# A change to a kernel

A Trainium2 kernel in raw Bass. Each change is traced through the code before it is run; then its result is given, and at the end why.

## The inputs

From the reference program:

~~~python
kernel_name = 'mk_decoder_preln_d2_seqx_r8_989d7f'
~~~

The reference program's inputs, by name, type and shape:

~~~text
x: float32 [64, 64, 128]
ctx_1024: float32 [64, 64, 128]
L0_attn_Wq: float32 [128, 128]
L0_attn_Wk: float32 [128, 128]
L0_attn_Wv: float32 [128, 128]
L0_attn_Wbeta: float32 [128, 4]
L0_attn_Wo: float32 [128, 128]
L0_attn_g_norm: float32 [32]
L0_xattn_Wq: float32 [128, 128]
L0_xattn_Wk: float32 [128, 128]
L0_xattn_Wv: float32 [128, 128]
L0_xattn_Wo: float32 [128, 128]
L0_ffn_Wqkv: float32 [6, 128, 3072]
L0_ffn_q_scale: float32 [6, 64]
L0_ffn_k_scale: float32 [6, 64]
L0_ffn_Wo: float32 [6, 1024, 128]
L0_ffn_ln_g: float32 [6, 128]
L0_ffn_ln_b: float32 [6, 128]
L0_ffn_W1: float32 [6, 128, 682]
L0_ffn_b1: float32 [6, 682]
L0_ffn_W2: float32 [6, 341, 128]
L0_ffn_b2: float32 [6, 128]
L1_attn_Wq: float32 [128, 128]
L1_attn_bq: float32 [128]
L1_attn_Wk: float32 [128, 128]
L1_attn_bk: float32 [128]
L1_attn_Wv: float32 [128, 128]
L1_attn_bv: float32 [128]
L1_attn_Wo: float32 [128, 128]
L1_attn_bo: float32 [128]
L1_xattn_Wi_w: float32 [8, 384]
L1_xattn_Wi_b: float32 [8]
L1_xattn_Wf_w: float32 [8, 384]
L1_xattn_Wf_b: float32 [8]
L1_xattn_gn_w: float32 [128]
L1_xattn_gn_b: float32 [128]
L1_ffn_gate: float32 [128, 16]
L1_ffn_W1: float32 [16, 128, 256]
L1_ffn_b1: float32 [16, 256]
L1_ffn_W2: float32 [16, 256, 128]
L1_ffn_b2: float32 [16, 128]
~~~

## The kernel

This version passes the check below. Parts that the changes do not touch are left out, as marked.

~~~python
from contextlib import ExitStack
import numpy as np
import concourse.bass as bass
from concourse import mybir
F32 = mybir.dt.float32
U32 = mybir.dt.uint32
BF = mybir.dt.bfloat16
ALU = mybir.AluOpType
ACT = mybir.ActivationFunctionType
AX = mybir.AxisListType.X
NT = 32
DEPTH = 6
DI = 341
BLK = [(0, 128), (128, 128), (256, 85)]
NEG = -2.0 ** 100
def shape_constants():
    c = {}
    i = np.arange(128)
    b, s = i // 64, i % 64
    same = b[:, None] == b[None, :]
    c["ident"] = np.eye(128)
    sh = np.zeros((128, 128))
# ... lines 23 to 34 left out
    c["id32"] = np.tile(np.eye(32), (4, 1))
# ... lines 36 to 53 left out
    c["rotc"] = np.tile(np.concatenate([cq, ck], 1), (2, 1))
    c["rots"] = np.tile(np.concatenate([sq, sk], 1), (2, 1))
# ... lines 56 to 59 left out
    c["iota"] = np.tile(np.arange(16.0), (128, 1))
    return {k: np.ascontiguousarray(v, dtype=np.float32) for k, v in c.items()}
MARKS = {}
ENG = ("pe", "act", "dve", "pool")
AB_ORDER = {
# ... lines 65 to 70 left out
DE_ORDER = {
# ... lines 72 to 87 left out
EXPERTS = "ABCDEFGHIJKLMNOP"
C_ORDER = {
# ... lines 90 to 97 left out
NORM = ("d1", "d2", "d3", "d", "d4")
# ... lines 99 to 106 left out
SLOT = {"ab": 12.999, "c": 11.246, "de": 24.357}
BEGIN = {
# ... lines 109 to 112 left out
EMPTIED = {
# ... lines 114 to 120 left out
AB_EMPTIED = {
# ... lines 122 to 127 left out
AB_PAIRS = ("G", "s", "u")
DE_EMPTIED = {
# ... lines 130 to 136 left out
DE_PAIRS = ("s", "G", "u")
class Unit:
    def __init__(self, kind, stage, ring, base, **at):
        self.kind, self.stage, self.ring = kind, stage, ring
        self.base = dict(base)
        self.marks = MARKS[kind + "f" if at.get("last") or at.get("l") == 0 and kind == "C1" else kind]
        self.count = dict.fromkeys(ENG, 0)
        self.at = at
        for e in ENG:
            base[e] += len(self.marks[e])
    def on(self, e, mark):
        return f"{self.stage}_{e}{self.ring}", self.base[e] + self.marks[e].index(mark) + 1
    def name(self, e, mark, sems):
        assert self.marks[e][self.count[e]] == mark, (self.kind, e, mark, self.marks[e][self.count[e]])
        self.count[e] += 1
        return sems[f"{self.stage}_{e}{self.ring}"]
# ... lines 153 to 155 left out
    def __init__(self, eng, sems):
        self.eng, self.sems, self.got = eng, sems, {}
    def wait_ge(self, name, value):
        if self.got.get(name, 0) < value:
            self.eng.wait_ge(self.sems[name], value)
            self.got[name] = value
def ring_units(kinds, stage, rings):
    base = [dict.fromkeys(ENG, 0) for _ in range(rings)]
    out, before = [], [None] * rings
    for n, k in enumerate(kinds):
        if k is None:
            out.append(None)
            continue
        u = Unit(k[0], stage, n % rings, base[n % rings], **k[1])
        u.prev = before[n % rings]
        before[n % rings] = u
        out.append(u)
    return out
def build(nc, din, out, stages=("A", "B", "C", "D", "E", "F"), depth=DEPTH):
    with ExitStack() as ctx:
        def sb(name, shape, dt=F32):
            return ctx.enter_context(nc.sbuf_tensor(name, shape, dt))
        PS = [ctx.enter_context(nc.psum_tensor(f"ps{p}", [128, 1024], F32)) for p in range(4)]
        bank = [PS[i // 2][:, 512 * (i % 2):512 * (i % 2) + 512] for i in range(8)]
# ... lines 180 to 182 left out
        OF = 8192
        O1, O2, OQS = OF, OF + 682, OF + 1066
        WB = sb("WB", [128, OF + 1066 + 128])
        SETS = {
            "a": ("ident", "WA", "lev", "id32", "upd64", "WoA", "gA"),
            "b": ("XWq", "XWk", "XWv", "XWo", "causm", "hm8"),
            "c": ("shift", "bandm", "rotc", "rots", "lng", "lnb", "b1"),
            "d": ("upd", "id64", "hm16", "half", "caus01", "iota", "D_W", "D_b", "D_Wo", "D_bo", "E_W", "E_b", "E_gw", "E_gb", "F_gate", "F_b1", "F_b2"),
        }
        T = {n: sb("t_" + n, list(din[n].shape)) for names in SETS.values() for n in names}
        ident = T["ident"]
        halfn = sb("halfn", [128, 8])
        woA = sb("woA", [128, 128])
        rc = sb("rc", [128, 2, 2, 64])
        rs = sb("rs", [128, 2, 2, 64])
        XS = sb("XS", [128, 4, 128])
        BIG = sb("BIG", [128, 25600])
        BUF = [BIG[:, 6400 * p:6400 * p + 6400] for p in range(4)]
# ... lines 201 to 209 left out
        def bc_mid(ap, n):
            return ap.unsqueeze(1).broadcast_to([ap.shape[0], n, ap.shape[1]])
        def bc(ap, n):
            return ap.unsqueeze(2).broadcast_to([ap.shape[0], ap.shape[1], n])
        def g64(ap):
            return ap.rearrange("p (g j) -> p g j", j=64)
        def v64(ap):
            return ap.rearrange("p (h d) -> p h d", d=64)
        def h3(ap):
            return ap.rearrange("p (h d) -> p h d", d=32)
        AB = ring_units([("AB", dict(t=t)) for t in range(NT)] if "A" in stages else [], "ab", 8)
# ... lines 221 to 229 left out
        CC = ring_units(kinds, "c", 12)
        uC1 = {(u.at["l"], u.at["t"]): u for u in CC if u and u.kind == "C1"}
        uC2 = {(u.at["l"], u.at["g"]): u for u in CC if u and u.kind == "C2"}
        DE = ring_units([("DE", dict(t=t)) for t in range(NT)] if "D" in stages else [], "de", 8)
        last1, last2 = uC1.get((depth - 1, NT - 1)), uC2.get((depth - 1, 7))
        def unit(seq, n):
            return seq[n] if 0 <= n < len(seq) else None
        def x_in(t):
            return f"x{t // 4}", 16
        def c1_x(t, stage):
            got = x_in(t)
            if AB:
                got = AB[t].on("dve", "y")
            if "C" < stage and uC2:
                got = uC2[(depth - 1, t // 4)].on("dve", "x")
            if "D" < stage and DE:
                got = DE[t].on("dve", "xP")
            return got
        def after_one(u):
            return [AB[29 + 2 * u.at["t"]].on("pe", "w")] if AB and u.at["l"] == 0 and u.at["t"] < 2 else []
        def after_two(u):
            if not AB or u.at["l"] or u.at["t"] > 2:
                return []
            return [[AB[31].on("pe", "w"), AB[30].on("pe", "y")], [AB[30].on("pe", "y"), AB[31].on("pe", "y")], [AB[31].on("pe", "y")]][u.at["t"]]
# ... lines 254 to 256 left out
        sems = {n: ctx.enter_context(nc.semaphore("s_" + n)) for n in names}
        block = ctx.enter_context(nc.Block())
        def qkv_free(l):
            return [uC1[(l, NT - 1)].on("pe", "o")]
        def ab_bufs(u):
            b, t = Tiles(), u.at["t"]
            one = BIG[:, 3200 * (t % 4):3200 * (t % 4) + 3200]
            two = BIG[:, 12800 + 3712 * (t % 3):16512 + 3712 * (t % 3)]
            b.xnA, b.xA, b.SQ, b.QKB, b.R = one[:, 0:128], one[:, 128:256], one[:, 256:512], one[:, 512:896], one[:, 896:1024]
            b.TT, b.QM, b.AT, b.CX, b.BT = one[:, 1024:1408], one[:, 1408:1664], one[:, 1664:1792], one[:, 1792:1920], one[:, 1920:2432]
            b.E, b.D, b.X, b.Z, b.W = (one[:, 2432 + 128 * i:2560 + 128 * i] for i in range(5))
            b.ON, b.oT = b.xnA, b.xA
            b.xnB, b.xc, b.On, b.OT = two[:, 0:128], two[:, 128:384], two[:, 3456:3584], two[:, 3584:3712]
            b.k4, b.qT = two[:, 384:896], two[:, 896:1024]
            b.P, b.PT = ([two[:, 1408 + 1024 * n + 512 * i:1920 + 1024 * n + 512 * i] for i in range(2)] for n in range(2))
            b.V9, b.sm, b.st, b.mv = V9[t % 4], sm_[t % 8], st_[t % 8], mv_[t % 8]
            return b
        def before(u, k):
            n = NT * u.at["l"] + u.at["t"] - k
            return uC1[(n // NT, n % NT)] if n >= 0 else None
        def c_bufs(u, h):
            b, n = Tiles(), 2 * (NT * u.at["l"] + u.at["t"]) + int(h)
            one = BIG[:, 2560 * (n % 4):2560 * (n % 4) + 2560]
            two = BIG[:, 10240 + 2048 * (n % 6):12288 + 2048 * (n % 6)]
            b.T1, b.T2, b.sq = one[:, 0:1024], one[:, 1024:2048], one[:, 2048:2560]
            b.qT, b.kT, b.VV, b.P = (two[:, 512 * i:512 * i + 512] for i in range(4))
            b.PT, b.OT = b.qT, b.kT
            return b
        def c_OT(u):
            n = 2 * (NT * u.at["l"] + u.at["t"]) % 6
            two = BIG[:, 10240 + 2048 * n:14336 + 2048 * n].rearrange("p (f c) -> p f c", f=2)
            return two[:, :, 512:1024].rearrange("p f (g c) -> p f g c", c=128)
        def c_xT(u):
            c = 25088 + 128 * (u.at["t"] % 4)
            return BIG[:, c:c + 128]
        def c2_bufs():
            b, buf = Tiles(), BIG[:, 22528:25088]
            b.xn, b.xT, b.hT = buf[:, 0:512], buf[:, 512:1024], buf[:, 1024:2560]
            return b
        def de_bufs(u):
# ... lines 297 to 300 left out
            b.xn1, b.xT1, b.qk, b.sq, b.qn = one[:, 0:128], one[:, 128:256], one[:, 256:512], one[:, 512:768], one[:, 768:1024]
            b.k4, b.qT, b.On, b.oT = one[:, 1024:1536], one[:, 1536:1664], one[:, 3712:3840], one[:, 3840:3968]
            b.P, b.PT = ([one[:, 1664 + 1024 * n + 512 * i:2176 + 1024 * n + 512 * i] for i in range(2)] for n in range(2))
            b.xn2, b.xc, b.k2 = two[:, 0:128], two[:, 128:384], two[:, 384:640]
# ... lines 305 to 310 left out
        def schedule(e):
            due = []
            for seq, order, stage in ((AB, AB_ORDER, "ab"), (CC, C_ORDER, "c"), (DE, DE_ORDER, "de")):
                items = [(o[:-1], int(o[-1])) for o in order[e].split()]
                for n in range(len(seq) + 10):
                    for j, (ph, lag) in enumerate(items):
                        u = unit(seq, n - lag)
                        if u and stage == "c" and (u.kind[1] != ph[0] or ph[1:] in NORM and u.at["l"]):
                            continue
                        if u:
                            due.append((BEGIN[stage][e] + SLOT[stage] * (n + j / len(items)), u, ph[1:] if stage == "c" else ph))
            return [d[1:] for d in sorted(due, key=lambda d: d[0])]
# ... lines 323 to 326 left out
        def take(u, ph, marks, wide, banks):
            nonlocal turn
            turn += turn % wide
            u.bank[ph], u.after[ph] = turn % banks, ()
            for i in range(wide):
                u.after[ph] += full[(turn + i) % banks]
                full[(turn + i) % banks] = tuple((u, *m.split()) for m in marks)
            turn += wide
# ... lines 335 to 356 left out
        AB_READS = {"R": "J", "Q": "J", "q": "D", "d1": "b1", "d2": "b2", "d3": "b3", "d4": "b4", "U": "V", "N": "O", "w": "w",
                    "s0": "s", "s1": "s", "r": "u", "n": "u", "y": "y"}
        def twin(u, rows):
            return PS[u.bank["G"] // 2][rows, :].rearrange("p (k c) -> p k c", k=2)[:, :, 0:256].rearrange("p k (h c) -> p k h c", h=2)
        DE_READS = {"a": "J", "v": "J", "c0": "s", "c1": "s", "r": "u", "n": "u", "w": "w", "ge": "g", "cs": "cs", "md": "om",
# ... lines 362 to 364 left out
        def pair(u, c):
            return PS[u.bank["G"] // 2][:, :].rearrange("p (n c) -> p n c", n=2)[:, :, c:c + 256].rearrange("p n (g j) -> p n g j", j=64)
        def weighted(u):
            return PS[u.bank["u"] // 2][:, :].rearrange("p (n c) -> p n c", n=2)[:, :, 0:72].rearrange("p n (h d) -> p n h d", d=9)
        def program(ab, c1, c2, de, name):
            for u, ph in schedule(name):
                {"AB": ab, "C1": c1, "C2": c2, "DE": de}[u.kind](u, ph)
# ... lines 372 to 376 left out
            def consts(s):
                for n in SETS[s]:
                    eng.dma_start(T[n][:, :], din[n]).then_inc(sems["k_" + s], 16)
# ... lines 380 to 388 left out
            def attn_weights(l):
                b = 4096 * (l % 2)
                eng.dma_start(WB[:, b:b + 3072], din["Wqkv"][l]).then_inc(sems[f"wat{l % 2}"], 16)
                eng.dma_start(WB[:, b + 3072:b + 4096].rearrange("p (g n) -> p g n", g=8),
                              din["Wo"][l].rearrange("(g p) n -> p g n", p=128)).then_inc(sems[f"wat{l % 2}"], 16)
                if l:
                    w.wait_ge("rope", 6 * l)
                eng.dma_start(WB[:, OQS:OQS + 128], din["qs"][l]).then_inc(sems["wq"], 16)
            def ffn_weights(l):
                eng.dma_start(WB[:, O1:O1 + 682], din["W1"][l]).then_inc(sems["wf"], 16)
                eng.dma_start(WB[85:86, O2 + 256:O2 + 384], din["b2r"][l]).then_inc(sems["wf"], 16)
                for i, (r0, n) in enumerate(BLK):
                    eng.dma_start(WB[0:n, O2 + 128 * i:O2 + 128 * i + 128], din["W2"][l, r0:r0 + n, :]).then_inc(sems["wf"], 16)
            def shift(l, g):
                for i in range(4):
                    w.wait_ge(*uC1[(l, 4 * g + i)].on("dve", "o"))
                if g or l:
                    w.wait_ge(*uC2[(l, g - 1) if g else (l - 1, 7)].on("dve", "tr"))
                for r in (0, 64):
                    eng.dma_start(XS[r + 1:r + 64, :, 64:128], y_sb[r:r + 63, 4 * g:4 * g + 4, 64:128]).then_inc(sems["shift"], 16)
            def context(i):
                w.wait_ge(*uC2[(depth - 1, i)].on("dve", "x"))
                eng.dma_start(c_sb[:, 4 * i:4 * i + 4, :], cv[:, 4 * i:4 * i + 4, :]).then_inc(sems[f"c{i}"], 16)
            def expert_weights_1():
                eng.dma_start(WB[:, 0:4096].rearrange("p (e h) -> p e h", e=16),
                              din["F_W1"].rearrange("e d h -> d e h")).then_inc(sems["wm1"], 16)
            def expert_weights_2():
                for i in range(8):
                    eng.dma_start(WB[:, 4096 + 512 * i:4608 + 512 * i].rearrange("p (e k d) -> p e k d", e=2, k=2),
                                  din["F_W2"][2 * i:2 * i + 2].rearrange("e (k p) d -> p e k d", p=128)).then_inc(sems["wm2"], 16)
# ... lines 419 to 458 left out
        def _(te):
            w = Waits(te, sems)
            def mm(o, l, r, start=True, stop=True, check=True):
                return te.matmul(o, l, r, start=start, stop=stop, skip_group_check=not check)
            def tr(o, i):
                n = i.shape[0]
                return te.transpose(o, i, ident[0:n, 0:n])
            def blocks16(dst, lhs, rhs):
                for h in range(4):
                    c = slice(32 * h, 32 * h + 32)
                    for q in range(4):
                        r = slice(32 * q, 32 * q + 32)
                        o = mm(dst[r, c], lhs[r, c], rhs[r, c])
                return o
            def pe_ab(u, ph):
# ... lines 474 to 476 left out
                K = bank[u.bank.get(ph, 0)]
# ... lines 478 to 489 left out
                elif ph in ("G", "D"):
# ... lines 491 to 493 left out
                    qb, kT = b.TT[:, 0:256].rearrange("p (j c) -> p j c", j=2), b.TT[:, 256:384]
                    at = [(K2[h // 2], slice(32 * h, 32 * h + 32), 64 * ((h + half) % 2), 128 * (h % 2)) for h in range(4)]
                    for k, r, q, c in at:
                        mm(k[q:q + 64, c:c + 128].rearrange("p (j c) -> p j c", j=2), kT[r, q:q + 64], qb[r, :, q:q + 64])
                    for k, r, q, c in at:
                        o = mm(k[q + 32:q + 64, c + 64:c + 96], kT[r, q + 32:q + 64], qb[r, 1, q + 32:q + 64])
                elif ph[0] == "a":
                    n = int(ph[1])
                    w.wait_ge(*u.on("dve", f"t{n - 1}"))
                    w.wait_ge(*u.on("pool", "l"))
                    o = blocks16(K, b.BT[:, 128 * n - 128:128 * n], b.D)
                elif ph[0] == "b":
                    w.wait_ge(*u.on("act", "a" + ph[1]))
                    o = blocks16(K, b.E, b.X) if ph[1] < "4" else blocks16(K, b.X, b.E)
                elif ph == "Z":
                    w.wait_ge(*u.on("dve", "R"))
                    w.wait_ge(*u.on("dve", "d4"))
                    o = blocks16(K, b.E, b.R)
                elif ph == "W":
                    w.wait_ge(*u.on("act", "C"))
                    w.wait_ge(*u.on("act", "Z"))
                    for h in range(4):
                        c = slice(32 * h, 32 * h + 32)
                        for q in (0, 64):
                            o = mm(K[q + 32:q + 64, c], b.CX[q:q + 32, c], b.Z[q:q + 32, c])
                elif ph == "V":
                    w.wait_ge(*u.on("act", "W"))
                    for h in range(4):
                        c = slice(32 * h, 32 * h + 32)
                        for r in (slice(32, 64), slice(96, 128)):
                            o = mm(K[r, c], b.E[r, c], b.W[r, c])
                elif ph == "O":
                    w.wait_ge(*u.on("dve", "q"))
                    w.wait_ge(*u.on("dve", "U"))
                    for h in range(4):
                        c = slice(32 * h, 32 * h + 32)
                        for q in (slice(0, 64), slice(64, 128)):
                            o = mm(K[q, c], b.QM[q, 64 * h:64 * h + 64], b.Z[q, c])
                elif ph == "o":
                    w.wait_ge(*u.on("dve", "N"))
                    o = tr(K[:, 0:128], b.ON)
                elif ph == "w":
                    w.wait_ge(*u.on("act", "o"))
                    w.wait_ge("const", 3)
                    o = mm(K[:, 0:128], b.oT, woA[:, :])
                elif ph == "x":
                    w.wait_ge(f"c{t // 4}", 16)
                    tr(K[:, 128:256], c_sb[:, t, :])
                    w.wait_ge(*u.on("dve", "xn2"))
                    o = tr(K[:, 0:128], b.xnB)
                elif ph == "v":
                    w.wait_ge("k_b", 16 * len(SETS["b"]))
                    w.wait_ge(*u.on("act", "x"))
                    o = mm(K[:, 0:128], b.xc[:, 128:256], T["XWv"][:, :])
                elif ph == "q":
                    w.wait_ge("k_b", 16 * len(SETS["b"]))
                    w.wait_ge(*u.on("act", "x"))
                    mm(K[:, 0:128], T["XWq"][:, :], b.xc[:, 0:128])
                    o = mm(K[:, 128:256], T["XWk"][:, :], b.xc[:, 128:256])
                elif ph == "s":
                    w.wait_ge(*u.on("act", "q"))
                    o = scores(u.bank[ph], b.qT, b.k4, 512)
                elif ph[0] == "p":
                    w.wait_ge(*u.on("act", "e" + ph[1]))
                    for i in range(4):
                        o = tr(K[:, 128 * i:128 * i + 128], b.P[int(ph[1])][:, 128 * i:128 * i + 128])
                elif ph == "u":
                    for m in ("v", "p0", "p1"):
                        w.wait_ge(*u.on("act", m))
                    o = weighted16(u.bank[ph], b.PT, b.V9)
                elif ph == "t":
                    w.wait_ge(*u.on("dve", "n"))
                    o = tr(K[:, 0:128], b.On)
                elif ph == "y":
                    w.wait_ge(*u.on("act", "t"))
                    o = mm(K[:, 0:128], b.OT, T["XWo"][:, :])
                o.then_inc(u.name("pe", ph, sems), 1)
            def scores(k, qT, km, n):
                def half(a, bb):
                    return a[:, 0:n].rearrange("p (i b c) -> p i b c", b=2, c=64)[:, :, bb, :]
                for bb in range(2):
                    for g in range(4):
                        r, par = slice(32 * g, 32 * g + 32), 64 * (g % 2)
                        o = mm(half(bank[k + g // 2][par:par + 64, :], bb), qT[r, 64 * bb:64 * bb + 64], half(km[r, :], bb))
                return o
            def weighted16(k, PT, V):
                for j in range(8):
                    c = 128 * (j % 4) + 64 * (j // 4)
                    for n in range(2):
                        for bb in range(2):
                            q, r, v = slice(64 * bb, 64 * bb + 64), slice(64 * (bb ^ n), 64 * (bb ^ n) + 64), 72 * n + 9 * j
                            o = mm(bank[k + n][r, 9 * j:9 * j + 9], PT[n][q, c:c + 64], V[q, v:v + 9])
                return o
            def pe_bank(u, ph):
                for v, e, m in u.after[ph]:
                    w.wait_ge(*v.on(e, m))
                return bank[u.bank[ph]] if ph in u.bank else None
            def half(hf, par):
                return slice(64 * (par ^ hf), 64 * (par ^ hf) + 64)
            def prime(h):
                w.wait_ge("k_a", 16 * len(SETS["a"]))
                for v, e, m in primed[h]:
                    w.wait_ge(*v.on(e, m))
                for i in range(4):
                    o = mm(bank[6 + h][:, 128 * i:128 * i + 128], ident[:, :], ident[:, :], start=(i == 0), stop=(i == 3))
                o.then_inc(sems["prime"], 1)
            def pe_c1(u, ph):
                l, t, h = u.at["l"], u.at["t"], ph[-1]
                K, b = pe_bank(u, ph), c_bufs(u, int(h) if h in "01" else 0)
                if ph == "x":
                    w.wait_ge("const", 3)
                    if l + t == 0:
                        prime(0)
                        prime(1)
                    if l == 0:
                        w.wait_ge(*u.on("dve", "d4"))
                    else:
                        w.wait_ge(*uC2[(l - 1, t // 4)].on("dve", "o"))
                    tr(K[:, 0:128], y_sb[:, t, :]).then_inc(u.name("pe", ph, sems), 1)
                elif ph[0] in "qkv":
                    w.wait_ge(f"wat{l % 2}", 32 * (l // 2 + 1))
                    w.wait_ge(*u.on("act", "x"))
                    c = 4096 * (l % 2) + 1024 * "qkv".index(ph[0]) + 512 * int(h)
                    mm(K, c_xT(u), WB[:, c:c + 512]).then_inc(u.name("pe", ph, sems), 1)
                elif ph[0] in "ab":
                    w.wait_ge(*u.on("pool", "n" + h))
                    for i in range(4):
                        c = 512 * (ph[0] == "b") + 128 * i
                        o = tr(K[:, 128 * i:128 * i + 128], b.T1[:, c:c + 128])
                    o.then_inc(u.name("pe", ph, sems), 1)
                elif ph == "s":
                    for m in ("a0", "b0", "f0", "a1", "b1", "f1"):
                        w.wait_ge(*u.on("act", m))
                    for i in range(8):
                        for hf in range(2):
                            b, K = c_bufs(u, hf), bank[u.bank[f"s{hf}"]]
                            for par in range(2):
                                c, r = slice(64 * i, 64 * i + 64), slice(64 * par, 64 * par + 64)
                                o = mm(K[half(hf, par), c], b.qT[r, c], b.kT[r, c], start=False, stop=i == 7, check=False)
                    o.then_inc(u.name("pe", ph, sems), 1)
                elif ph[0] == "p":
                    w.wait_ge(*u.on("pool", "p" + h))
                    for i in range(4):
                        o = tr(K[:, 128 * i:128 * i + 128], b.P[:, 128 * i:128 * i + 128])
                    o.then_inc(u.name("pe", ph, sems), 1)
                elif ph == "y":
                    for m in ("p0", "v0", "p1", "v1"):
                        w.wait_ge(*u.on("act", m))
                    for hf in range(2):
                        b = c_bufs(u, hf)
                        for i in range(8):
                            hp, par = i // 2, i % 2
                            c, r = 256 * hf + 64 * hp, 128 * hp + half(hf, par).start
                            for bb in range(2):
                                q = slice(64 * bb, 64 * bb + 64)
                                o = mm(bank[u.bank[f"y{bb}"]][64 * par:64 * par + 64, c:c + 64],
                                       b.VV[q, 64 * i:64 * i + 64], b.PT[q, r:r + 64])
                    o.then_inc(u.name("pe", ph, sems), 1)
                elif ph == "o":
                    w.wait_ge(*u.on("act", "o0"))
                    w.wait_ge(*u.on("act", "o1"))
                    for hf in range(2):
                        b = c_bufs(u, hf)
                        for i in range(4):
                            c = 4096 * (l % 2) + 3072 + 512 * hf + 128 * i
                            o = mm(K[:, 0:128], b.OT[:, 128 * i:128 * i + 128], WB[:, c:c + 128], start=(hf + i == 0), stop=(hf + i == 4))
                    o.then_inc(u.name("pe", ph, sems), 1)
            def pe_c2(u, ph):
                l, g = u.at["l"], u.at["g"]
                K, b = pe_bank(u, ph), c2_bufs()
                if ph == "tr":
                    w.wait_ge(*u.on("dve", "tr"))
                    for i in range(4):
                        o = tr(K[:, 128 * i:128 * i + 128], b.xn[:, 128 * i:128 * i + 128])
                    o.then_inc(u.name("pe", ph, sems), 1)
                elif ph[0] in "ga":
                    r0, m = BLK[int(ph[1])]
                    w.wait_ge("wf", 80 * (l + 1))
                    w.wait_ge(*u.on("act", "tr"))
                    c = O1 + r0 + (DI if ph[0] == "g" else 0)
                    mm(K[0:m, :], WB[:, c:c + m], b.xT).then_inc(u.name("pe", ph, sems), 1)
                elif ph == "o":
                    for n in range(3):
                        w.wait_ge(*u.on("dve", f"a{n}"))
                    for i in range(4):
                        for n, (r0, m) in enumerate(BLK):
                            m += n == 2
                            o = mm(K[:, 128 * i:128 * i + 128], b.hT[0:m, 512 * n + 128 * i:512 * n + 128 * i + 128],
                                   WB[0:m, O2 + 128 * n:O2 + 128 * n + 128], start=(n == 0), stop=(n == 2))
                    o.then_inc(u.name("pe", ph, sems), 1)
            def pe_de(u, ph):
                t, b = u.at["t"], de_bufs(u)
                for v, e, m in u.after[ph]:
                    w.wait_ge(*v.on(e, m))
                K = bank[u.bank[ph]]
                if ph == "X1":
                    w.wait_ge("k_d", 16 * len(SETS["d"]))
                    w.wait_ge(*u.on("dve", "xn1"))
                    o = tr(K[:, 0:128], b.xn1)
                elif ph == "J":
                    w.wait_ge(*u.on("act", "X1"))
                    o = mm(K[:, 0:384], b.xT1, T["D_W"][:, :])
                elif ph == "T":
                    w.wait_ge(*u.on("dve", "qn"))
                    tr(K[:, 0:128], b.qn[:, 0:128])
                    o = tr(K[:, 128:256], b.qn[:, 128:256])
                elif ph == "s":
                    w.wait_ge(*u.on("act", "T"))
                    o = scores(u.bank[ph], b.qT, b.k4, 512)
                elif ph in ("p0", "p1"):
                    w.wait_ge(*u.on("pool", "m" + ph[1]))
                    for i in range(4):
                        o = tr(K[:, 128 * i:128 * i + 128], b.P[int(ph[1])][:, 128 * i:128 * i + 128])
                elif ph == "u":
                    w.wait_ge(*u.on("dve", "v"))
                    for m in ("p0", "p1"):
                        w.wait_ge(*u.on("act", m))
                    o = weighted16(u.bank[ph], b.PT, b.V9)
                elif ph == "t":
                    w.wait_ge(*u.on("dve", "n"))
                    o = tr(K[:, 0:128], b.On)
                elif ph == "w":
                    w.wait_ge(*u.on("act", "t"))
                    o = mm(K[:, 0:128], b.oT, T["D_Wo"][:, :])
                elif ph == "xc":
                    w.wait_ge(f"c{t // 4}", c_again)
                    tr(K[:, 128:256], c_sb[:, t, :])
                    w.wait_ge(*u.on("dve", "xn2"))
                    o = tr(K[:, 0:128], b.xn2)
                elif ph == "g":
                    w.wait_ge(*u.on("act", "xc"))
                    xT, cT = b.xc[:, 0:128], b.xc[:, 128:256]
                    mm(K[:, 0:16], xT, T["E_W"][:, 0:16], stop=False)
                    mm(K[:, 0:16], cT, T["E_W"][:, 16:32], start=False, stop=False)
                    o = mm(K[:, 0:16], cT, T["E_W"][:, 32:48], start=False)
                elif ph == "cs":
                    w.wait_ge(*u.on("dve", "ls"))
                    o = mm(K[:, 0:8], T["upd"][:, :], b.sm[:, 2, 8:16])
                elif ph == "G":
                    w.wait_ge(*u.on("pool", "gb"))
                    for n in range(2):
                        for i in range(2):
                            tr(bank[u.bank[ph] + n][:, 256 + 128 * i:384 + 128 * i], b.GB[:, 256 * n + 128 * i:256 * n + 128 * i + 128])
                    w.wait_ge(*u.on("act", "xc"))
                    o = scores(u.bank[ph], b.xc[:, 0:128], b.k2, 256)
                elif ph == "om":
                    w.wait_ge(*u.on("dve", "mm"))
                    for q in range(2):
                        o = mm(K[64 * q:64 * q + 64, 0:8], T["id64"][:, :], b.sm[:, 3, 8 + 8 * q:16 + 8 * q])
                elif ph == "ct":
                    w.wait_ge(*u.on("dve", "C"))
                    for i in range(4):
                        o = tr(K[:, 128 * i:128 * i + 128], b.C[:, 128 * i:128 * i + 128])
                elif ph == "av":
                    w.wait_ge(*u.on("act", "vc"))
                    w.wait_ge(*u.on("act", "ct"))
                    for h in range(8):
                        c = 256 * (h // 4) + 128 * (h % 2) + 64 * (h // 2 % 2)
                        for q in (slice(0, 64), slice(64, 128)):
                            o = mm(K[q, 17 * h:17 * h + 17], b.CT[q, c:c + 64], b.V17[q, 17 * h:17 * h + 17])
                elif ph == "X3":
                    w.wait_ge(*u.on("dve", "xn3"))
                    o = tr(K[:, 0:128], b.xn3)
                elif ph == "g3":
                    w.wait_ge(*u.on("act", "X3"))
                    o = mm(K[:, 0:16], b.xT3, T["F_gate"][:, :])
                elif ph == "gT":
                    w.wait_ge(*u.on("dve", "gg"))
                    o = tr(K[0:16, 0:128], b.M)
                elif ph == "b2":
                    w.wait_ge(*u.on("act", "gT"))
                    o = mm(K[:, 0:128], b.GT, T["F_b2"][0:16, :])
                elif ph[0] == "h":
                    c = 256 * EXPERTS.index(ph[1])
                    w.wait_ge("wm1", 16)
                    w.wait_ge(*u.on("act", "X3"))
                    mm(K[:, 0:128], WB[:, c:c + 128], b.xT3)
                    o = mm(K[:, 128:256], WB[:, c + 128:c + 256], b.xT3)
                elif ph[0] == "o":
                    e_ = EXPERTS.index(ph[1])
                    c = 4096 + 256 * e_
                    w.wait_ge("wm2", 128)
                    w.wait_ge(*u.on("act", "h" + ph[1]))
                    w.wait_ge(*u.on("act", "k" + ph[1]))
                    mm(K[:, 0:128], b.hid[e_ % 4][:, 0:128], WB[:, c:c + 128], stop=False)
                    o = mm(K[:, 0:128], b.hid[e_ % 4][:, 128:256], WB[:, c + 128:c + 256], start=False)
                o.then_inc(u.name("pe", ph, sems), 1)
            program(pe_ab, pe_c1, pe_c2, pe_de, "pe")
        @block.scalar
        def _(se):
            w = Waits(se, sems)
            def copy(o, i):
                return se.activation(o, i, ACT.Copy)
            def act(o, i, f, bias=None, scale=None):
                kw = {}
                if bias is not None:
                    kw["bias"] = bias
                if scale is not None:
                    kw["scale"] = scale
                return se.activation(o, i, f, **kw)
            loaded = [None]
            def table(name):
                if loaded[0] != name:
                    se.preload_act_table_set(name)
                    loaded[0] = name
            table("natural_log_exp_and_others")
            w.wait_ge("k_a", 16 * len(SETS["a"]))
            def restore(o, K):
                copy(o[0:64, :], K[0:64, 0:128])
                copy(o[64:128, 0:64], K[64:128, 64:128])
                return copy(o[64:128, 64:128], K[64:128, 0:64])
            def act_ab(u, ph):
                b, sm = ab_bufs(u), ab_bufs(u).sm
                K = bank[u.bank[{"j": "J", "C": "G", "D": "G"}.get(ph, ph)]] if ph[0] != "e" else None
                if ph[0] == "e":
                    w.wait_ge(*u.on("pool", "u" + ph[1]))
                    o = act(b.P[int(ph[1])], b.P[int(ph[1])], ACT.Exp)
                else:
                    w.wait_ge(*u.on("pe", {"j": "J", "C": "D"}.get(ph, ph)))
                if ph == "X":
                    o = copy(b.xA, K[:, 0:128])
                elif ph == "J":
                    o = act(b.SQ, K[:, 0:256], ACT.Square)
                elif ph == "j":
                    o = act(sm[:, 1, 0:4], K[:, 384:388], ACT.Exp, scale=-1.0)
                elif ph == "T":
                    o = copy(b.TT, K[:, 0:384])
                elif ph == "D":
                    o = copy(b.AT.rearrange("p (k h c) -> p k h c", k=2, h=2), twin(u, slice(None))[:, :, :, 64:96])
                elif ph == "C":
                    for q in (slice(0, 32), slice(64, 96)):
                        o = copy(b.CX[q, :].rearrange("p (k h c) -> p k h c", k=2, h=2), twin(u, q)[:, :, :, 96:128])
                elif ph[0] == "a":
                    o = copy(b.X, K[:, 0:128])
                elif ph == "Z":
                    o = copy(b.Z, K[:, 0:128])
                elif ph == "W":
                    for q in (slice(32, 64), slice(96, 128)):
                        o = copy(b.W[q, :], K[q, 0:128])
                elif ph == "O":
                    o = act(b.SQ[:, 0:128], K[:, 0:128], ACT.Square)
                elif ph == "o":
                    o = copy(b.oT, K[:, 0:128])
                elif ph == "x":
                    o = copy(b.xc, K[:, 0:256])
                elif ph == "v":
                    w.wait_ge("const", 2)
                    o = copy(b.V9[:, :].rearrange("p (h d) -> p h d", d=9)[:, :, 0:8], K[:, 0:128].rearrange("p (h d) -> p h d", d=8))
                elif ph == "q":
                    w.wait_ge("k_b", 16 * len(SETS["b"]))
                    copy(b.qT, K[:, 0:128])
                    for i in range(4):
                        o = act(b.k4[:, 128 * i:128 * i + 128], K[:, 128:256], ACT.Copy, scale=T["hm8"][:, i:i + 1])
                elif ph[0] == "p":
                    o = copy(b.PT[int(ph[1])], K)
                elif ph == "t":
                    o = restore(b.OT, K)
                o.then_inc(u.name("act", ph, sems), 1)
            def act_c1(u, ph):
                h = ph[-1]
                b = c_bufs(u, int(h) if h in "01" else 0)
                K = None if ph in "eh" else bank[u.bank[{"o": "y", "f": "s"}.get(ph[0], ph[0]) + ph[1:]]]
                two, three, four = before(u, 2), before(u, 3), before(u, 4)
                if ph == "x":
                    w.wait_ge(*u.on("pe", "x"))
                    for m in ("q0", "q1", "k0", "k1", "v0", "v1") if four else ():
                        w.wait_ge(*four.on("pe", m))
                    copy(c_xT(u)[0:64, :], K[0:64, 0:128])
                    o = copy(g64(c_xT(u)[64:128, :])[:, :, 1:64], g64(K[64:128, 0:128])[:, :, 0:63])
                elif ph[0] in "qk":
                    w.wait_ge(*u.on("pe", ph))
                    if ph[0] == "k":
                        w.wait_ge(*u.on("dve", "r" + h))
                    elif two:
                        w.wait_ge(*two.on("dve", "l" + h))
                    for s in after_one(u):
                        w.wait_ge(*s)
                    o = act(b.sq, K, ACT.Square)
                elif ph[0] == "v":
                    w.wait_ge(*u.on("pe", ph))
                    if three:
                        w.wait_ge(*three.on("pe", "y"))
                    for s in after_two(u):
                        w.wait_ge(*s)
                    o = copy(b.VV, K)
                elif ph[0] in "ab":
                    w.wait_ge(*u.on("pe", ph))
                    if three:
                        w.wait_ge(*three.on("pe", "y"))
                        w.wait_ge(*three.on("pe", "o"))
                    for s in after_two(u):
                        w.wait_ge(*s)
                    o = copy(b.qT if ph[0] == "a" else b.kT, K)
                elif ph == "e":
                    table("natural_log_exp_and_others")
                    w.wait_ge(*u.on("dve", "n"))
                    o = act(sm_[u.at["t"] % 4][:, 5, 0:32], sm_[u.at["t"] % 4][:, 2, 0:32], ACT.Ln)
                elif ph == "h":
                    table("natural_log_exp_and_others")
                    w.wait_ge(*u.on("act", "e"))
                    o = act(sm_[u.at["t"] % 4][:, 5, 0:32], sm_[u.at["t"] % 4][:, 5, 0:32], ACT.Exp, scale=-0.5)
                elif ph[0] == "s":
                    table("natural_log_exp_and_others")
                    w.wait_ge(*u.on("dve", ph))
                    if three:
                        w.wait_ge(*three.on("pe", "p" + h))
                    for s in after_two(u):
                        w.wait_ge(*s)
                    for i in range(8):
                        m = 8 * int(h) + i
                        sm = sm_[u.at["t"] % 4]
                        o = act(b.P[:, 64 * i:64 * i + 64], K[:, 64 * i:64 * i + 64], ACT.Exp, bias=sm[:, 3, m:m + 1])
                elif ph[0] == "f":
                    one = before(u, 1)
                    if one:
                        w.wait_ge(*one.on("act", "s" + h))
                    else:
                        w.wait_ge("prime", 1 + int(h))
                        w.wait_ge("k_c", 16 * len(SETS["c"]))
                    o = copy(g64(K), bc_mid(T["bandm"][:, :], 8))
                elif ph[0] == "p":
                    w.wait_ge(*u.on("pe", ph))
                    o = copy(b.PT, K)
                elif ph[0] == "o":
                    w.wait_ge(*u.on("pe", "y"))
                    o = copy(c_OT(u)[:, :, :, 64 * int(h):64 * int(h) + 64], K.rearrange("p (f g i) -> p f g i", f=2, i=64))
                o.then_inc(u.name("act", ph, sems), 1)
            def act_c2(u, ph):
                l, g = u.at["l"], u.at["g"]
                K, b = bank[u.bank[ph]] if ph != "sh" else None, c2_bufs()
                if ph == "sh":
                    for i in range(4):
                        w.wait_ge(*uC1[(l, 4 * g + i)].on("dve", "o"))
                    if g or l:
                        w.wait_ge(*uC2[(l, g - 1) if g else (l - 1, 7)].on("dve", "tr"))
                    o = copy(XS[:, :, 0:64], y_sb[:, 4 * g:4 * g + 4, 0:64])
                elif ph == "tr":
                    w.wait_ge(*u.on("pe", "tr"))
                    o = act(b.xT, K, ACT.Identity, bias=T["lnb"][:, l:l + 1], scale=T["lng"][:, l:l + 1])
                elif ph[0] == "g":
                    n = int(ph[1])
                    m = BLK[n][1]
                    table("gelu_and_others")
                    w.wait_ge(*u.on("pe", ph))
                    w.wait_ge("ones", 1)
                    o = act(b.hT[0:m, 512 * n:512 * n + 512], K[0:m, :], ACT.Gelu, bias=T["b1"][0:m, 6 * l + 3 + n:6 * l + 4 + n])
                o.then_inc(u.name("act", ph, sems), 1)
            def act_de(u, ph):
                t, b, sm = u.at["t"], de_bufs(u), de_bufs(u).sm
                if ph in ("ln", "lx", "e0", "e1", "g1", "g2", "ex", "em", "x3"):
                    table("natural_log_exp_and_others")
                K = bank[u.bank[ph]] if ph in u.bank else None
                if ph in u.bank and ph[0] != "h":
                    w.wait_ge(*u.on("pe", ph))
                if ph == "X1":
                    o = copy(b.xT1, K[:, 0:128])
                elif ph == "sq":
                    w.wait_ge(*u.on("dve", "a"))
                    o = act(b.sq, b.qk, ACT.Square)
                elif ph == "T":
                    w.wait_ge("k_b", 16 * len(SETS["b"]))
                    copy(b.qT, K[:, 0:128])
                    for i in range(4):
                        o = act(b.k4[:, 128 * i:128 * i + 128], K[:, 128:256], ACT.Copy, scale=T["hm8"][:, i:i + 1])
                elif ph == "ln":
                    w.wait_ge(*u.on("dve", "n0"))
                    o = act(sm[:, 5, 0:32], sm[:, 2, 0:32], ACT.Ln)
                elif ph == "lx":
                    w.wait_ge(*u.on("act", "ln"))
                    o = act(sm[:, 5, 0:32], sm[:, 5, 0:32], ACT.Exp, scale=-0.5)
                elif ph in ("e0", "e1"):
                    w.wait_ge(*u.on("dve", "c" + ph[1]))
                    o = act(b.P[int(ph[1])], b.P[int(ph[1])], ACT.Exp, scale=0.25 / 1.5)
                elif ph in ("p0", "p1"):
                    o = copy(b.PT[int(ph[1])], K)
                elif ph == "t":
                    o = restore(b.oT, K)
                elif ph == "xc":
                    w.wait_ge("k_d", 16 * len(SETS["d"]))
                    copy(b.xc, K[:, 0:256])
                    for i in range(2):
                        o = act(b.k2[:, 128 * i:128 * i + 128], K[:, 128:256], ACT.Copy, scale=T["hm16"][:, i:i + 1])
                elif ph == "vc":
                    w.wait_ge(f"c{t // 4}", c_again)
                    w.wait_ge("const", 2)
                    if t >= 3:
                        w.wait_ge(*DE[t - 3].on("pe", "av"))
                    o = copy(b.V17[:, :].rearrange("p (h d) -> p h d", d=17)[:, :, 0:16], c_sb[:, t, :].rearrange("p (h d) -> p h d", d=16))
                elif ph == "g1":
                    w.wait_ge(*u.on("dve", "ab"))
                    o = act(sm[:, 1, 24:32], sm[:, 1, 16:24], ACT.Exp, scale=-1.0)
                elif ph == "g2":
                    w.wait_ge(*u.on("act", "g1"))
                    o = act(sm[:, 2, 0:8], sm[:, 1, 24:32], ACT.Ln, bias=1.0)
                elif ph == "ex":
                    w.wait_ge(*u.on("pool", "d2"))
                    o = act(b.Dm, b.Dm, ACT.Exp)
                elif ph == "em":
                    w.wait_ge(*u.on("dve", "md"))
                    o = act(sm[:, 4, 8:16], sm[:, 4, 0:8], ACT.Exp, scale=-1.0)
                elif ph == "ct":
                    o = copy(b.CT, K)
                elif ph == "h2":
                    w.wait_ge(*u.on("dve", "h2"))
                    o = act(b.H2, b.H, ACT.Square)
                elif ph == "X3":
                    o = copy(b.xT3, K[:, 0:128])
                elif ph == "x3":
                    w.wait_ge(*u.on("dve", "m3"))
                    o = act(b.L, bank[u.bank["g3"]][:, 0:16], ACT.Exp, bias=sm[:, 1, 0:1])
                elif ph == "gT":
                    o = copy(b.GT, K[0:16, 0:128])
                elif ph[0] in "hk":
                    e_, half = EXPERTS.index(ph[1]), "hk".index(ph[0])
                    w.wait_ge(*u.on("pe", "h" + ph[1]))
                    if e_ >= 4:
                        w.wait_ge(*u.on("pe", "o" + EXPERTS[e_ - 4]))
                    o = act(b.hid[e_ % 4][:, 128 * half:128 * half + 128], bank[u.bank["h" + ph[1]]][:, 128 * half:128 * half + 128], ACT.Relu,
                            bias=T["F_b1"][:, 2 * e_ + half:2 * e_ + half + 1])
                o.then_inc(u.name("act", ph, sems), 1)
            program(act_ab, act_c1, act_c2, act_de, "act")
        @block.vector
        def _(ve):
            w = Waits(ve, sems)
            def tt(o, a, b, op):
                return ve.tensor_tensor(o, a, b, op)
            def ts(o, a, s1, s2, op0, op1=None):
                if op1 is None:
                    return ve.tensor_scalar(o, a, s1, None, op0)
                return ve.tensor_scalar(o, a, s1, s2, op0, op1)
            def stt(o, a, s, b, op0, op1):
                return ve.scalar_tensor_tensor(out=o, in0=a, scalar=s, in1=b, op0=op0, op1=op1)
            def red(o, a, op, negate=False):
                return ve.tensor_reduce(o, a, AX, op, negate=negate)
            w.wait_ge("k_a", 16 * len(SETS["a"]))
            w.wait_ge("const", 2)
            ts(woA[:, :], T["WoA"][:, :], T["gA"][:, 0:1], None, ALU.mult).then_inc(sems["const"], 1)
            def dve_ab(u, ph):
                t, b, sm = u.at["t"], ab_bufs(u), ab_bufs(u).sm
                x = x_sb[:, t, :]
                K = bank[u.bank[AB_READS[ph].replace("D", "G")]] if ph in AB_READS else None
                if ph in AB_READS:
                    w.wait_ge(*u.on("pe", AB_READS[ph]))
                if ph in ("st", "st2"):
                    if ph == "st":
# ... lines 1039 to 1079 left out
                elif ph == "q":
                    w.wait_ge(*u.on("act", "C"))
                    o = tt(b.QM.rearrange("p (k h c) -> p k h c", k=2, h=2), twin(u, slice(None))[:, :, :, 0:64],
                           T["upd64"][:, :].unsqueeze(1).unsqueeze(1).broadcast_to([128, 2, 2, 64]), ALU.mult)
                elif ph == "m":
# ... lines 1085 to 1096 left out
                elif ph == "U":
                    w.wait_ge(*u.on("act", "Z"))
                    for r in (slice(32, 64), slice(96, 128)):
                        o = tt(b.Z[r, :], b.Z[r, :], K[r, 0:128], ALU.subtract)
                elif ph == "so":
# ... lines 1102 to 1121 left out
                elif ph == "n":
                    w.wait_ge(*u.on("dve", "r"))
                    o = tt(b.On.rearrange("p (n h d) -> p n h d", n=2, d=8), weighted(u)[:, :, :, 0:8],
                           sm[:, 4, 0:16].rearrange("p (n h) -> p n h", n=2).unsqueeze(3).broadcast_to([128, 2, 8, 8]), ALU.mult)
                o.then_inc(u.name("dve", ph, sems), 1)
            def dve_c1(u, ph):
# ... lines 1128 to 1151 left out
                else:
# ... lines 1153 to 1155 left out
                    s8 = 16 * int(h) + 8 * a
                    m8 = slice(8 * int(h), 8 * int(h) + 8)
                    if ph[0] in "qk":
                        K = bank[u.bank[ph]]
                        c = slice(512 * a, 512 * a + 512)
                        w.wait_ge(*u.on("act", ph))
                        w.wait_ge("rope", 6 * (l + 1))
# ... lines 1163 to 1232 left out
            def dve_de(u, ph):
                t, b, sm = u.at["t"], de_bufs(u), de_bufs(u).sm
                x = x_sb[:, t, :]
                if ph in DE_READS:
                    w.wait_ge(*u.on("pe", DE_READS[ph]))
                    K = bank[u.bank[DE_READS[ph]]]
# ... lines 1239 to 1294 left out
                elif ph == "n":
                    w.wait_ge(*u.on("dve", "r"))
                    o = tt(b.On.rearrange("p (n h d) -> p n h d", n=2, d=8), weighted(u)[:, :, :, 0:8],
                           sm[:, 4, 0:16].rearrange("p (n h) -> p n h", n=2).unsqueeze(3).broadcast_to([128, 2, 8, 8]), ALU.mult)
                elif ph == "w":
# ... lines 1300 to 1425 left out
        def _(pe_):
            w = Waits(pe_, sems)
            def tt(o, a, b, op):
                return pe_.tensor_tensor(o, a, b, op)
            def inv_root(o, a, n):
                return pe_.tensor_tensor(o, a, halfn[:, 0:n], ALU.pow)
# ... lines 1432 to 1504 left out
            def pool_c2(u, ph):
                w.wait_ge(*u.on("dve", "ep"))
                inv_root(sm_[4][:, 0, 8:12], sm_[4][:, 0, 0:4], 4).then_inc(u.name("pool", ph, sems), 1)
            def pool_de(u, ph):
# ... lines 1509 to 1520 left out
                elif ph in ("m0", "m1"):
                    P = b.P[int(ph[1])]
# ... lines 1523 to 1541 left out
def layout(inp):
# ... lines 1543 to 1548 left out
    d["gA"] = np.tile(f["L0_attn_g_norm"], 4).reshape(128, 1)
# ... lines 1550 to 1581 left out
def kernel(**inputs):
# ... lines 1583 to 1587 left out
    for name, a in layout(inputs).items():
        arrays[f"in_{name}"] = a
        din[name] = nc.dram_tensor(f"in_{name}", a.shape, _mybir.dt.from_np(a.dtype), kind="ExternalInput").ap()
    out = nc.dram_tensor("out_0", (4096, 128), F32, kind="ExternalOutput").ap()
# ... lines 1592 to 1595 left out
~~~

## The check

Each version is built for the chip and then run in the instruction-level simulator with its race detector on. The run must end, and the outputs must be finite and agree with the reference within bounds. A version can fail by a data race, a semaphore race, a deadlock, NaN or inf, wrong values, a read of memory that it has not written, or a refusal by the build. The simulator fills memory that was never written with NaN and refuses most reads of bytes that still belong to an earlier tile. The race detector takes semaphore waits and drains, with what follows from them, as order. Queue order serves between TensorE's matmuls and transposes, except in the row-tile case below; on another engine it does not order a compute instruction's write after an earlier compute instruction's read, whatever the distance. It also counts as data races, when nothing orders them, two engines on one PSUM bank and 32-partition quadrant, reads included; two matmuls from different row tiles of one tiling mode into one bank and quadrant; and two Pool instructions in which different Q7 cores both read or both write the same 16 partitions, the cores being counted from each operand's start partition. A wait on an engine's compute instruction covers its earlier compute instructions. Most reads of SBUF or PSUM bytes last written under another tensor's name are refused, padding included.

## Change 1, to the kernel above

~~~diff
--- before.py
+++ after.py
@@ -563,7 +563,7 @@
                     o = weighted16(u.bank[ph], b.PT, b.V9)
                 elif ph == "t":
                     w.wait_ge(*u.on("dve", "n"))
-                    o = tr(K[:, 0:128], b.On)
+                    o = unturn(K, b.On)
                 elif ph == "y":
                     w.wait_ge(*u.on("act", "t"))
                     o = mm(K[:, 0:128], b.OT, T["XWo"][:, :])
@@ -575,6 +575,11 @@
                     for g in range(4):
                         r, par = slice(32 * g, 32 * g + 32), 64 * (g % 2)
                         o = mm(half(bank[k + g // 2][par:par + 64, :], bb), qT[r, 64 * bb:64 * bb + 64], half(km[r, :], bb))
+                return o
+            def unturn(K, On):
+                mm(K[0:64, 0:128], On[:, 0:64], ident[:, :])
+                mm(K[64:128, 0:64], On[:, 64:128], ident[:, 64:128])
+                o = mm(K[64:128, 64:128], On[:, 64:128], ident[:, 0:64])
                 return o
             def weighted16(k, PT, V):
                 for j in range(8):
@@ -711,7 +716,7 @@
                     o = weighted16(u.bank[ph], b.PT, b.V9)
                 elif ph == "t":
                     w.wait_ge(*u.on("dve", "n"))
-                    o = tr(K[:, 0:128], b.On)
+                    o = unturn(K, b.On)
                 elif ph == "w":
                     w.wait_ge(*u.on("act", "t"))
                     o = mm(K[:, 0:128], b.oT, T["D_Wo"][:, :])
@@ -798,10 +803,6 @@
                     loaded[0] = name
             table("natural_log_exp_and_others")
             w.wait_ge("k_a", 16 * len(SETS["a"]))
-            def restore(o, K):
-                copy(o[0:64, :], K[0:64, 0:128])
-                copy(o[64:128, 0:64], K[64:128, 64:128])
-                return copy(o[64:128, 64:128], K[64:128, 0:64])
             def act_ab(u, ph):
                 b, sm = ab_bufs(u), ab_bufs(u).sm
                 K = bank[u.bank[{"j": "J", "C": "G", "D": "G"}.get(ph, ph)]] if ph[0] != "e" else None
@@ -847,7 +848,7 @@
                 elif ph[0] == "p":
                     o = copy(b.PT[int(ph[1])], K)
                 elif ph == "t":
-                    o = restore(b.OT, K)
+                    o = copy(b.OT, K[:, 0:128])
                 o.then_inc(u.name("act", ph, sems), 1)
             def act_c1(u, ph):
                 h = ph[-1]
@@ -967,7 +968,7 @@
                 elif ph in ("p0", "p1"):
                     o = copy(b.PT[int(ph[1])], K)
                 elif ph == "t":
-                    o = restore(b.oT, K)
+                    o = copy(b.oT, K[:, 0:128])
                 elif ph == "xc":
                     w.wait_ge("k_d", 16 * len(SETS["d"]))
                     copy(b.xc, K[:, 0:256])
~~~

### Trace

**Step 1, the hunks in order.**
- `pe_ab`, phase `t`: one full transpose of `b.On` into `K[:, 0:128]` becomes `unturn(K, b.On)`.
- New helper `unturn` after `scores`: three matmuls, outputs `K[0:64, 0:128]`, `K[64:128, 0:64]`, `K[64:128, 64:128]`, stationary `On[:, 0:64]` or `On[:, 64:128]`, moving `ident`.
- `pe_de`, phase `t`: the same replacement.
- ScalarE: `restore`, three copies, is removed.
- `act_ab` `t`: one copy `b.OT <- K[:, 0:128]`.
- `act_de` `t`: one copy `b.oT <- K[:, 0:128]`.
No semaphore, mark, bank assignment or buffer is altered.

**Step 2, values on the upper half.** Before, the transpose gave K[r, c] = On[c, r], and `copy(o[0:64, :], K[0:64, 0:128])` kept rows 0 to 63. The Trainium skill (TensorE: Matmul & The Clock Gate) gives a matmul as lhsT.T @ rhs. The first matmul has lhsT `On[:, 0:64]` as [128, 64] and rhs `ident` as [128, 128], giving [64, 128] with K[r, c] = On[c, r]. For r = 5, c = 70 both forms give On[70, 5]. Equal.

**Step 3, values on the lower half.** Are the two identity halves swapped the right way? Old: o[64+r, c] for c < 64 came from K[64+r, 64+c] = On[64+c, 64+r]. New: the second matmul sums On[k, 64+r] * ident[k, 64+c], which picks k = 64+c, so On[64+c, 64+r]. Old: o[64+r, 64+c] = K[64+r, c] = On[c, 64+r]. New: the third uses `ident[:, 0:64]`, so k = c, giving On[c, 64+r]. With r = 3, c = 10: columns 10 and 74 of row 67 hold On[74, 67] and On[10, 67] both ways. This agrees with `weighted16`, which for n = 1 writes rows `64 * (bb ^ n)`, swapping the batches of heads 8 to 15. The swap is now undone on TensorE and no longer on ScalarE, exactly once.

**Step 4, shapes and placement.** The outputs are [64, 128], [64, 64] and [64, 64]; the moving widths are 128 and 64, below 512. The end byte within the bank is 512, below 2048. Contraction is over partitions 0 to 127, and outputs start at partition 0 or 64, which are legal column positions. The operands are fp32 in SBUF and the output fp32 in PSUM.

**Step 5, does a later start flag destroy an earlier piece?** `mm` defaults to start=True, stop=True. The second and third share a bank and quadrants 2 and 3. The third clears the written-bits of that bank in these quadrants. The PSUM page says that only bits are cleared, not data, and unwritten bytes stay readable. No later matmul adds to columns 0:64. Each group is already stopped when the next opens, so none is open across another. Values survive.

**Step 6, the seeded banks.** `pe_c1` `s` accumulates with start=False onto data that ScalarE wrote, relying on the bits that `prime` sets in banks 6 and 7. Could `unturn` clear them? It writes only `bank[u.bank["t"]]`, the bank that phase `t` already had, and other phases such as `y` issue start=True matmuls in the rotation. `prime` waits on `primed[h]` before its own writes. The bank counts passed to `take` are in omitted lines; the assignment itself is not changed, and the start=True outputs cover no bank that `t` did not write before.

**Step 7, row-tile conflicts.** `weighted16` contracts over 64-row slices and precedes `t`. In `unturn` all three contractions span 128 rows, so there is no second row tile among them. Against earlier users of the same bank, `for v, e, m in u.after[ph]` waits in `pe_de` for the readers of that bank, and such readers themselves waited for the matmuls. `pe_ab` has its waits in omitted lines 474 to 476, untouched. Between column tiles, the outputs are disjoint partitions, and the second and third are in one column tile with disjoint columns. TensorE matmuls start and complete in program order.

**Step 8, completion seen by ScalarE.** `unturn` returns the third matmul, and `o.then_inc(u.name("pe", ph, sems), 1)` adds 1 once, as before. A wait on that value covers the first two: the TensorE page has matmuls complete in order. `w.wait_ge(*u.on("pe", ...))` in `act_ab` and `w.wait_ge(*u.on("pe", ph))` in `act_de` precede the copy. There is no early read.

**Step 9, does anything read `On` or overwrite it meanwhile?** `w.wait_ge(*u.on("dve", "n"))` still stands before `unturn`. Phase `n` writes 2 * 8 * 8 = 128 columns over 128 partitions, so both lhsT halves are fully written. This matters more now, as a NaN times a zero of `ident` would spread; no column is left unwritten. A later overwriter that waits on this `t` or its followers is covered, since the increment sits on the last reader.

**Step 10, `ident`.** The old transpose read `ident[0:128, 0:128]`, the same 128 x 128 bytes that the three matmuls read. It is written once by the `k_a` loads, and the removed `tr` needed the same arrival. In `pe_de`, `X1` waits `k_d` and reads `ident` earlier; no read moves ahead of it. Identity products add exact zeros, so any rounding is far below the bounds.

**Step 11, the single copy.** K rows 0 to 127, columns 0:128, go to `b.OT = two[:, 3584:3712]`, 128 columns, or `b.oT = one[:, 3840:3968]`, 128 columns. The bytes are those the three copies wrote. The increment is on this copy, and PE `y` or `w` waits `act t`. Releasing the bank after this copy covers all its reads. Reuse of OT by unit t + 3 is ordered through the same preceding waits; none stood inside `restore`.

**Step 12, names.** The ScalarE functions are printed and `restore` was called only in the two changed places. `unturn` is defined before `program(pe_ab, ...)` runs, in the scope holding `mm` and `ident`. `scores` keeps its own `return o`.

**Step 13, weighing.** No fault is met. The riskiest access is the third matmul into quadrants that the second has just written with another start flag; it closes because start clears bits only, the columns are disjoint and nothing accumulates. The hidden `take` calls leave a small doubt. The forecast is a pass.

Verdict before the run: it passes the check (chance of passing: 95 in 100).

### Result

The version passed the check.

## Why change 1 passed

A near version failed with a data race:

~~~text
PsumBankConflict: PSUM bank conflict (core 0): PE WRITE(ps3) and the earlier PE WRITE(ps3) both use PSUM bank 6, partitions 0-31, and nothing orders them: the earlier instruction is PE instruction #809 and engine PE is only synchronized with PE instructions through #784. PSUM collision: two Tensor Engine matmuls from different row tiles (stationary operands at SBUF partitions 0 and 64, tiling mode 64x64) write the same PSUM bank quadrant (partitions 0-63 and 0-63) without ordering. The PE array runs different row tiles of one tiling mode concurrently; on trn2 this is NRT error 1004 (PSUM_COLLISION) at 4 or more fp32 columns per matmul and silently wrong sums at 1-2 columns.
[cut]
~~~

From that version to this one:

~~~diff
--- before.py
+++ after.py
@@ -578,8 +578,7 @@
                 return o
             def unturn(K, On):
-                for n in range(2):
-                    for bb in range(2):
-                        r, c = slice(64 * (bb ^ n), 64 * (bb ^ n) + 64), slice(64 * n, 64 * n + 64)
-                        o = mm(K[c, 64 * bb:64 * bb + 64], On[r, c], ident[r, r])
+                mm(K[0:64, 0:128], On[:, 0:64], ident[:, :])
+                mm(K[64:128, 0:64], On[:, 64:128], ident[:, 64:128])
+                o = mm(K[64:128, 64:128], On[:, 64:128], ident[:, 0:64])
                 return o
             def weighted16(k, PT, V):
~~~

The risk lies in how `unturn` splits the contraction. The near version looped over `bb` and took `On[r, c]` with `r` at 64 * (bb ^ n). For n = 0 its two matmuls had stationary operands at partitions 0 and 64, and both wrote `K[0:64, ...]` of one bank, in disjoint columns. For n = 1 both wrote `K[64:128, ...]`. The message reports exactly this kind of pair: stationary operands at partitions 0 and 64, mode 64x64, output partitions 0-63 in both, bank 6, nothing ordering them. It does not name the phase; the n = 0 pair of `unturn` is the likely one.

The rule comes from the message and from the Trainium skill's PSUM page: different row tiles of one tiling mode may not write one bank and quadrant at the same time, and queue order does not separate them.

The passing lines, such as `mm(K[0:64, 0:128], On[:, 0:64], ident[:, :])`, contract over all 128 partitions, so the three matmuls have no second row tile. The batch swap moves into the choice `ident[:, 64:128]` and `ident[:, 0:64]`. `weighted16` keeps 64-row slices safely: within each bank, its two row tiles write opposite 64-partition halves.

On a chip. No chip run of this version is shown, and a pass in the simulator leaves that open.

The trace in hindsight. The forecast was right. Step 7 decided it: "all three contractions span 128 rows, so there is no second row tile among them". Steps 2 and 3 rightly recount the swap. Step 13 names the second start flag as the riskiest point, while the near run shows that the row tiles were; step 7 had already closed that. Step 6 and part of step 7 rested on left-out lines (the `take` calls and the waits of `pe_ab`), and step 11 on the left-out buffer period in `de_bufs`. The pass settles those doubts for the simulator only.

To carry over. When a matmul is split into pieces written to one PSUM bank, list each piece's stationary start partition and row count beside its output quadrants. Unordered pieces from different row tiles of one tiling mode must not share a bank and quadrant, even in disjoint columns.
